# Attention phase: the state scan runs one block further ahead, with the tensor and vector engines' per-tick order rearranged to match

A Trainium2 kernel in raw Bass, reviewed for correctness before it was run.

## The reference

~~~python
import numpy as np
import jax
import jax.numpy as jnp
def _softmax(x, axis=-1):
    return jax.nn.softmax(x, axis=axis)
def _gelu(x):
    return jax.nn.gelu(x, approximate=True)
def _silu(x):
    return jax.nn.silu(x)
def _sigmoid(x):
    return jax.nn.sigmoid(x)
def _layernorm(x, axis=-1, eps=1e-05):
    m = jnp.mean(x, axis=axis, keepdims=True)
    v = jnp.var(x, axis=axis, keepdims=True)
    return (x - m) / jnp.sqrt(v + eps)
def _scatter_add(tgt, idx, src, axis=0):
    return tgt.at[idx].add(src)
def _segment_sum(src, seg, n):
    return jax.ops.segment_sum(src, seg, n)
kernel_name = 'mk_early_fusion_d1_tok_img256_r4_9b449a'
def setup_inputs(seed: int=0):
    np.random.seed(seed)
    _w = jnp.asarray
    def _rec_inputs():
        import jax
        import jax.numpy as jnp
        _rk = jax.random.key(seed)
        x = -0.000928989 + 1.00043 * jax.random.normal(jax.random.fold_in(_rk, 1), (128, 64, 64, 1), jnp.float32)
        txt = -0.0645857 + 1.41221 * jax.random.normal(jax.random.fold_in(_rk, 2), (128, 32, 64), jnp.float32)
        return (x, txt)
    x, txt = _rec_inputs()
    def _L0_tok_setup():
        import jax, jax.numpy as jnp
        import numpy as np
        L = 4
        M1 = 12
        M2 = 12
        BN_EPS = 1e-05
        def _fourier_layer(v, W1, W2):
            B, C, Sx, Sy = v.shape
            x_ft = jnp.fft.rfft2(v)
            out1 = jnp.einsum('bixy,ioxy->boxy', x_ft[:, :, :M1, :M2], W1)
            out2 = jnp.einsum('bixy,ioxy->boxy', x_ft[:, :, -M1:, :M2], W2)
            out_ft = jnp.zeros((B, C, Sx, Sy // 2 + 1), jnp.complex64)
            out_ft = out_ft.at[:, :, :M1, :M2].set(out1)
            out_ft = out_ft.at[:, :, Sx - M1:, :M2].set(out2)
            return jnp.fft.irfft2(out_ft, s=(Sx, Sy))
        key = jax.random.key(seed)
        ks = jax.random.split(key, 10)
        B, S, d_a, d_v, d_u = (16, 64, 3, 32, 1)
        return {'x': jax.random.normal(ks[0], (B, S, S, 1), jnp.float32), 'p_w': jax.random.normal(ks[1], (d_a, d_v), jnp.float32) * 0.3, 'p_b': jax.random.normal(ks[2], (d_v,), jnp.float32) * 0.1, 'fw1': jax.random.normal(ks[3], (L, d_v, d_v, M1, M2, 2), jnp.float32) * (1.0 / d_v), 'fw2': jax.random.normal(ks[4], (L, d_v, d_v, M1, M2, 2), jnp.float32) * (1.0 / d_v), 'w_w': jax.random.normal(ks[5], (L, d_v, d_v), jnp.float32) * (1.0 / np.sqrt(d_v)), 'w_b': jax.random.normal(ks[6], (L, d_v), jnp.float32) * 0.1, 'bn_g': jnp.ones((L, d_v), jnp.float32), 'bn_b': jnp.zeros((L, d_v), jnp.float32), 'q_w': jax.random.normal(ks[7], (d_v, d_u), jnp.float32) * 0.3, 'q_b': jax.random.normal(ks[8], (d_u,), jnp.float32) * 0.1}
    _L0_tok_all = _L0_tok_setup()
    _L0_tok_in = {k: v for k, v in _L0_tok_all.items() if k in ('p_w', 'p_b', 'fw1', 'fw2', 'w_w', 'w_b', 'bn_g', 'bn_b', 'q_w', 'q_b')}
    del _L0_tok_all
    def _L0_attn_setup():
        import jax, jax.numpy as jnp
        import numpy as np
        U_DECAY = 0.97
        X_DECAY = 0.97
        LN_EPS = 1e-05
        L1_EPS = 1e-12
        def _ln(x):
            m = jnp.mean(x, axis=-1, keepdims=True)
            v = jnp.mean((x - m) ** 2, axis=-1, keepdims=True)
            return (x - m) * jax.lax.rsqrt(v + LN_EPS)
        key = jax.random.key(seed)
        k0, k1, k2, k3 = jax.random.split(key, 4)
        B, T, d, n = (8, 64, 64, 256)
        embeddings = jax.random.normal(k0, (B, T, d), dtype=jnp.float32)
        E = jax.random.normal(k1, (d, n), dtype=jnp.float32) / n ** 0.5
        Dx = jax.random.normal(k2, (n, d), dtype=jnp.float32) / d ** 0.5
        Dy = jax.random.normal(k3, (n, d), dtype=jnp.float32) / d ** 0.5
        return {'embeddings': embeddings, 'E': E, 'Dx': Dx, 'Dy': Dy}
    _L0_attn_all = _L0_attn_setup()
    _L0_attn_in = {k: v for k, v in _L0_attn_all.items() if k in ('E', 'Dx', 'Dy')}
    del _L0_attn_all
    def _L0_ffn_setup():
        import jax, jax.numpy as jnp
        import numpy as np
        B, S, D, F, E, K = (8, 512, 64, 256, 8, 2)
        key = jax.random.key(seed)
        ks = jax.random.split(key, 10)
        s = 0.02
        return {'x': jax.random.normal(ks[0], (B, S, D), dtype=jnp.float32), 'Wr': jax.random.normal(ks[1], (D, E), dtype=jnp.float32) * s, 'W1s': jax.random.normal(ks[2], (D, F), dtype=jnp.float32) * s, 'b1s': jnp.zeros((F,), dtype=jnp.float32), 'W2s': jax.random.normal(ks[3], (F, D), dtype=jnp.float32) * s, 'b2s': jnp.zeros((D,), dtype=jnp.float32), 'W1p': jax.random.normal(ks[4], (E, D, F), dtype=jnp.float32) * s, 'b1p': jnp.zeros((E, F), dtype=jnp.float32), 'W2p': jax.random.normal(ks[5], (E, F, D), dtype=jnp.float32) * s, 'b2p': jnp.zeros((E, D), dtype=jnp.float32)}
    _L0_ffn_all = _L0_ffn_setup()
    _L0_ffn_in = {k: v for k, v in _L0_ffn_all.items() if k in ('Wr', 'W1s', 'b1s', 'W2s', 'b2s', 'W1p', 'b1p', 'W2p', 'b2p')}
    del _L0_ffn_all
    return {'x': x, 'txt': txt, 'L0_tok_p_w': _L0_tok_in['p_w'], 'L0_tok_p_b': _L0_tok_in['p_b'], 'L0_tok_fw1': _L0_tok_in['fw1'], 'L0_tok_fw2': _L0_tok_in['fw2'], 'L0_tok_w_w': _L0_tok_in['w_w'], 'L0_tok_w_b': _L0_tok_in['w_b'], 'L0_tok_bn_g': _L0_tok_in['bn_g'], 'L0_tok_bn_b': _L0_tok_in['bn_b'], 'L0_tok_q_w': _L0_tok_in['q_w'], 'L0_tok_q_b': _L0_tok_in['q_b'], 'L0_attn_E': _L0_attn_in['E'], 'L0_attn_Dx': _L0_attn_in['Dx'], 'L0_attn_Dy': _L0_attn_in['Dy'], 'L0_ffn_Wr': _L0_ffn_in['Wr'], 'L0_ffn_W1s': _L0_ffn_in['W1s'], 'L0_ffn_b1s': _L0_ffn_in['b1s'], 'L0_ffn_W2s': _L0_ffn_in['W2s'], 'L0_ffn_b2s': _L0_ffn_in['b2s'], 'L0_ffn_W1p': _L0_ffn_in['W1p'], 'L0_ffn_b1p': _L0_ffn_in['b1p'], 'L0_ffn_W2p': _L0_ffn_in['W2p'], 'L0_ffn_b2p': _L0_ffn_in['b2p']}
def reference(x, txt, L0_tok_p_w, L0_tok_p_b, L0_tok_fw1, L0_tok_fw2, L0_tok_w_w, L0_tok_w_b, L0_tok_bn_g, L0_tok_bn_b, L0_tok_q_w, L0_tok_q_b, L0_attn_E, L0_attn_Dx, L0_attn_Dy, L0_ffn_Wr, L0_ffn_W1s, L0_ffn_b1s, L0_ffn_W2s, L0_ffn_b2s, L0_ffn_W1p, L0_ffn_b1p, L0_ffn_W2p, L0_ffn_b2p):
    import jax
    import jax.numpy as jnp
    def _L0_tok_ref(x, p_w, p_b, fw1, fw2, w_w, w_b, bn_g, bn_b, q_w, q_b):
        import jax, jax.numpy as jnp
        import numpy as np
        L = 4
        M1 = 12
        M2 = 12
        BN_EPS = 1e-05
        def _fourier_layer(v, W1, W2):
            B, C, Sx, Sy = v.shape
            x_ft = jnp.fft.rfft2(v)
            out1 = jnp.einsum('bixy,ioxy->boxy', x_ft[:, :, :M1, :M2], W1)
            out2 = jnp.einsum('bixy,ioxy->boxy', x_ft[:, :, -M1:, :M2], W2)
            out_ft = jnp.zeros((B, C, Sx, Sy // 2 + 1), jnp.complex64)
            out_ft = out_ft.at[:, :, :M1, :M2].set(out1)
            out_ft = out_ft.at[:, :, Sx - M1:, :M2].set(out2)
            return jnp.fft.irfft2(out_ft, s=(Sx, Sy))
        B, Sx, Sy, _ = x.shape
        gx = jnp.broadcast_to(jnp.linspace(0.0, 1.0, Sx, dtype=jnp.float32)[None, :, None, None], (B, Sx, Sy, 1))
        gy = jnp.broadcast_to(jnp.linspace(0.0, 1.0, Sy, dtype=jnp.float32)[None, None, :, None], (B, Sx, Sy, 1))
        h = jnp.concatenate([x, gx, gy], axis=-1)
        v = h @ p_w + p_b
        v = jnp.transpose(v, (0, 3, 1, 2))
        for i in range(L):
            W1 = fw1[i, ..., 0] + 1j * fw1[i, ..., 1]
            W2 = fw2[i, ..., 0] + 1j * fw2[i, ..., 1]
            x1 = _fourier_layer(v, W1, W2)
            x2 = jnp.einsum('bcxy,cd->bdxy', v, w_w[i]) + w_b[i][None, :, None, None]
            v = x1 + x2
            mean = jnp.mean(v, axis=(0, 2, 3), keepdims=True)
            var = jnp.var(v, axis=(0, 2, 3), keepdims=True)
            v = (v - mean) * jax.lax.rsqrt(var + BN_EPS)
            v = v * bn_g[i][None, :, None, None] + bn_b[i][None, :, None, None]
            if i < L - 1:
                v = jax.nn.relu(v)
        out = jnp.einsum('bcxy,cu->bxyu', v, q_w) + q_b
        return jnp.squeeze(out)
    def _L0_attn_ref(embeddings, E, Dx, Dy):
        import jax, jax.numpy as jnp
        import numpy as np
        U_DECAY = 0.97
        X_DECAY = 0.97
        LN_EPS = 1e-05
        L1_EPS = 1e-12
        def _ln(x):
            m = jnp.mean(x, axis=-1, keepdims=True)
            v = jnp.mean((x - m) ** 2, axis=-1, keepdims=True)
            return (x - m) * jax.lax.rsqrt(v + LN_EPS)
        B, T, d = embeddings.shape
        n = E.shape[1]
        def step(carry, v_prev):
            x_state, rho = carry
            x_update = jax.nn.relu(v_prev @ Dx.T)
            x_t = X_DECAY * x_state + x_update
            x_t = x_t / jnp.maximum(jnp.sum(jnp.abs(x_t), axis=-1, keepdims=True), L1_EPS)
            a_star = jnp.einsum('bdn,bn->bd', rho, x_t)
            y_core = _ln(a_star) @ Dy.T
            y_t = jax.nn.relu(y_core) * jax.nn.relu(x_t)
            v_star = _ln(y_t @ E.T)
            rho_t = U_DECAY * rho + _ln(v_prev)[:, :, None] * x_t[:, None, :]
            return ((x_t, rho_t), v_star)
        x0 = jnp.zeros((B, n), dtype=embeddings.dtype)
        rho0 = jnp.zeros((B, d, n), dtype=embeddings.dtype)
        _, vs = jax.lax.scan(step, (x0, rho0), jnp.swapaxes(embeddings, 0, 1))
        return jnp.swapaxes(vs, 0, 1)
    def _L0_ffn_ref(x, Wr, W1s, b1s, W2s, b2s, W1p, b1p, W2p, b2p):
        import jax, jax.numpy as jnp
        import numpy as np
        B, S, D, F, E, K = (8, 512, 64, 256, 8, 2)
        gelu = lambda t: jax.nn.gelu(t, approximate=False)
        shared = gelu(x @ W1s + b1s) @ W2s + b2s
        rw = jax.nn.softmax(x @ Wr, axis=-1)
        topw, topi = jax.lax.top_k(rw, K)
        topw = topw / jnp.sum(topw, axis=-1, keepdims=True)
        mask = jnp.sum(jax.nn.one_hot(topi, E, dtype=topw.dtype) * topw[..., None], axis=-2)
        h = gelu(jnp.einsum('bsd,edf->bsef', x, W1p) + b1p)
        priv = jnp.einsum('bsef,efd->bsed', h, W2p) + b2p
        routed = jnp.einsum('bsed,bse->bsd', priv, mask)
        return shared + routed
    h = _L0_tok_ref(x, L0_tok_p_w, L0_tok_p_b, L0_tok_fw1, L0_tok_fw2, L0_tok_w_w, L0_tok_w_b, L0_tok_bn_g, L0_tok_bn_b, L0_tok_q_w, L0_tok_q_b)
    h = jnp.concatenate([h, txt], axis=1)
    h = h + _L0_attn_ref(_layernorm(h, axis=-1), L0_attn_E, L0_attn_Dx, L0_attn_Dy)
    h = h + _L0_ffn_ref(_layernorm(h, axis=-1), L0_ffn_Wr, L0_ffn_W1s, L0_ffn_b1s, L0_ffn_W2s, L0_ffn_b2s, L0_ffn_W1p, L0_ffn_b1p, L0_ffn_W2p, L0_ffn_b2p)
    return h
_drawn_inputs = setup_inputs
def setup_inputs(seed=0):
    import zlib
    import numpy as np
    out = dict(_drawn_inputs(seed))
    spreads = {'L0_tok_bn_g': (1.0, 0.2),
     'L0_tok_bn_b': (0.0, 0.1),
     'L0_ffn_b1s': (0.0, 0.8),
     'L0_ffn_b2s': (0.0, 0.1),
     'L0_ffn_b1p': (0.0, 0.8),
     'L0_ffn_b2p': (0.0, 0.1)}
    factors = {'L0_tok_p_b': 8.0,
     'L0_tok_w_b': 8.0,
     'L0_ffn_W1s': 3.651,
     'L0_ffn_W2s': 2.992,
     'L0_ffn_W1p': 5.174,
     'L0_ffn_W2p': 4.398}
    for name, (base, spread) in spreads.items():
        noise = np.random.default_rng([zlib.crc32(name.encode()), seed]).standard_normal(out[name].shape)
        drawn = base * np.exp(spread * noise) if base else spread * noise
        out[name] = jnp.asarray(drawn.astype(out[name].dtype))
    for name, factor in factors.items():
        out[name] = (out[name] * factor).astype(out[name].dtype)
    return out
~~~

## The kernel before

This version passed the check below.

Parts that the change does not touch are left out, as marked.

~~~python
from contextlib import ExitStack
import numpy as np
import concourse.bass as bass
from concourse import mybir
F32 = mybir.dt.float32
ALU = mybir.AluOpType
ACT = mybir.ActivationFunctionType
AX = mybir.AxisListType
P = 128
S = 64
C = 32
G = P // C
PX = S * S
M1 = M2 = 12
KX = 2 * M1
MODES = M1 * M2
HALF = MODES // 2
CH = 512
NCH = PX // CH
NB = 18
EPS = 1e-5
DECAY = 0.97
Y2, YZ, PAIR, DCZ = 0, 2 * NB + 1, 4 * NB + 2, 4 * NB + 13
ACC = DCZ + 2
def shape_constants():
# ... lines 26 to 33 left out
    dfty = np.stack([np.tile(row[32 * t:32 * t + 32], (4, 1)) for t in range(2)], 1)
# ... lines 35 to 41 left out
    idfty = np.tile(np.kron(np.eye(2), inv), (2, 1))
# ... lines 43 to 91 left out
    out = {
        "dfty": dfty, "dftx": dftx, "idftx": idftx.reshape(P, 2, 64), "idfty": idfty, "eye": np.eye(P),
        "groupsum": np.tile(np.eye(C), (4, 4)), "wtab": wtab / PX, "grid_px": px, "grid_ft": ft.reshape(2, 2, 3, 2, HALF),
# ... lines 95 to 117 left out
class Semaphores:
    def __init__(self, ctx, nc):
        def sem(name):
            return ctx.enter_context(nc.semaphore(name))
# ... lines 122 to 149 left out
        self.y_out1 = sem("y_out1")
        self.ix_done = sem("ix_done")
        self.s_ready = sem("s_ready")
        self.tt_done = sem("tt_done")
# ... lines 154 to 218 left out
PIECES = 8
# ... lines 220 to 237 left out
def image_phase(nc, sems, K, images, isp, fw, grid_mid):
    s = sems
    with ExitStack() as ctx:
        px = ctx.enter_context(nc.sbuf_tensor("im_u", [P, PX], F32))
        vt = ctx.enter_context(nc.sbuf_tensor("im_vt", [P, G, 1024], F32))
        at = ctx.enter_context(nc.sbuf_tensor("im_at", [P, 2, C, 32], F32))
        sp = ctx.enter_context(nc.sbuf_tensor("im_sp", [P, G, 32, 6], F32))
        flat = ctx.enter_context(nc.sbuf_tensor("im_flat", [P, PX], F32))
        mid = ctx.enter_context(nc.sbuf_tensor("im_mid", [P, 2, PX], F32))
        junk = ctx.enter_context(nc.sbuf_tensor("im_junk", [P, 2, PX], F32))
        ps = ctx.enter_context(nc.psum_tensor("im_ps", [P, 2, 4, CH], F32))
# ... lines 249 to 303 left out
def mix_phase(nc, sems, tag, K, B, xsp, ysp, par, layer, first, last, grid_ft):
    s = sems
    NP = 8
    PB = B // NP
    with ExitStack() as ctx:
        raw = ctx.enter_context(nc.sbuf_tensor(f"m_raw{tag}", [P, 2, 2, PB, HALF], F32))
        xm = ctx.enter_context(nc.sbuf_tensor(f"m_x{tag}", [P, 2, HALF, B], F32))
        yo = ctx.enter_context(nc.sbuf_tensor(f"m_y{tag}", [P, 2, B, 32], F32))
        yx = ctx.enter_context(nc.sbuf_tensor(f"m_yx{tag}", [P, 2, 2, CH], F32))
        junk = ctx.enter_context(nc.sbuf_tensor(f"m_j{tag}", [P, 4, CH], F32))
        zc = ctx.enter_context(nc.sbuf_tensor(f"m_z{tag}", [C, P], F32))
        yb = ctx.enter_context(nc.psum_tensor(f"m_py{tag}", [P, 2, 2, CH], F32))
        zb = ctx.enter_context(nc.psum_tensor(f"m_pz{tag}", [P, 2, 2, CH], F32))
# ... lines 317 to 505 left out
def norm_vector(nc, dve, s, K, B, n, first, scale_bias, w, t, st, ones, ps):
    ve = nc.vector
    scale, bias = scale_bias
    inv = 1.0 / (B * PX)
    c = Chain(dve, s.step)
# ... lines 511 to 545 left out
    c.then(ve.reciprocal(t[:, 12:13], t[:, 11:12]))
    c.then(ve.tensor_tensor(scale, t[:, 12:13], K["bn_g"][:, 0:1], ALU.mult))
    c.then(ve.scalar_tensor_tensor(out=t[:, 13:14], in0=t[:, 3:4], scalar=1.0 / PX, in1=K["w_b"][:, 0:1],
                                   op0=ALU.mult, op1=ALU.add))
    c.then(ve.tensor_tensor(t[:, 13:14], K["w_b"][:, 0:1], t[:, 13:14], ALU.subtract))
    c.then(ve.tensor_tensor(t[:, 13:14], t[:, 13:14], scale, ALU.mult))
    c.then(ve.tensor_tensor(bias, K["bn_b"][:, 0:1], t[:, 13:14], ALU.add))
    dve.sem_inc(s.aggr, 1)
# ... lines 554 to 583 left out
def field_phase(nc, sems, tag, K, V, ysp, xsp, n, images, fw, layer, scale_bias):
    s = sems
    first = images is not None
    scale, bias = scale_bias
    with ExitStack() as ctx:
        v = ctx.enter_context(nc.sbuf_tensor(f"p_v{tag}", [P, 2, 2, G, CH], F32))
        u = ctx.enter_context(nc.sbuf_tensor(f"p_u{tag}", [P, 2, 2, G, CH], F32))
        ysb = ctx.enter_context(nc.sbuf_tensor(f"p_y{tag}", [P, 2, 6, G, 32], F32))
        yt = ctx.enter_context(nc.sbuf_tensor(f"p_yt{tag}", [P, G, 6 * C], F32))
        st = ctx.enter_context(nc.sbuf_tensor(f"p_t{tag}", [P, 2, 32, C], F32))
        ps = ctx.enter_context(nc.psum_tensor(f"p_ps{tag}", [P, 2, 4, CH], F32))
        vt = ctx.enter_context(nc.sbuf_tensor(f"p_vt{tag}", [P, G, 1024], F32))
        at = ctx.enter_context(nc.sbuf_tensor(f"p_at{tag}", [P, 2, C, 32], F32))
        sp = ctx.enter_context(nc.sbuf_tensor(f"p_sp{tag}", [P, 2, G, 32, 6], F32))
        junk = ctx.enter_context(nc.sbuf_tensor(f"p_j{tag}", [P, 2, 2, CH], F32))
        n_w = ctx.enter_context(nc.sbuf_tensor(f"n_w{tag}", [P, ACC], F32))
        n_t = ctx.enter_context(nc.sbuf_tensor(f"n_t{tag}", [P, 16], F32))
        n_s = ctx.enter_context(nc.sbuf_tensor(f"n_s{tag}", [C, 8], F32))
        n_1 = ctx.enter_context(nc.sbuf_tensor(f"n_1{tag}", [P, P], F32))
# ... lines 603 to 674 left out
        def _(act):
            def evict(i, half):
                at_least(act, u_out[i % 2][half], 64 * (i // 2))
                for q in range(2):
                    act.wait_ge(s.um_done, 4 * i + 2 * half + q + 1)
                    nc.scalar.activation(u[:, i % 2, half, 2 * q:2 * q + 2, :], ps[:, i % 2, 2 * q:2 * q + 2, :],
                                         ACT.Relu, bias=bias, scale=scale).then_inc(s.uo_ready, 1)
            def squares(i, half):
                act.wait_ge(s.zq_done, 2 * i + half + 1)
# ... lines 684 to 698 left out
        def _(dve):
            ve = nc.vector
            def spectrum_turn(i):
                dve.wait_ge(y_in[i % 2], 16 * (i // 2) + 16)
                at_least(dve, s.ix_done, 2 * i)
                turn_spectrum(nc, yt, ysb[:, i % 2]).then_inc(s.yt_ready, 1)
            def inverse_turn(i, q):
                dve.wait_ge(s.ix_done, 2 * i + q + 1)
                if i >= 1:
                    dve.wait_ge(s.um_done, 4 * i - 1 + q)
# ... lines 709 to 748 left out
        def _(pe):
# ... lines 750 to 783 left out
            def spectrum(i, e):
# ... lines 785 to 787 left out
                for q in range(2):
                    inverse_x(nc, K, ps[:, 1 - e], yt, q).then_inc(s.ix_done, 1)
            def x_product(i, e, free=None):
                pe.wait_ge(s.a2_ready, 2 * i + 2)
# ... lines 792 to 829 left out
def project_phase(nc, sems, K, V, ysp, n, scale_bias, d, h_img):
    s = sems
    scale, bias = scale_bias
    B = G * n
    SETS = n // 4
    tiles = 6 + n
    with ExitStack() as ctx:
        def sb(name, shape):
            return ctx.enter_context(nc.sbuf_tensor("q_" + name, shape, F32))
# ... lines 839 to 848 left out
        ps = ctx.enter_context(nc.psum_tensor("q_ps", [P, 8, CH], F32))
# ... lines 850 to 878 left out
        def _(act):
# ... lines 880 to 882 left out
            act.wait_ge(s.aggr, 4)
            nc.scalar.activation(ysel[:, :, :], ymask[:, :, :], ACT.Identity, bias=q[:, 5:6], scale=q_s).then_inc(s.a_ready, 1)
            act.wait_ge(s.aggr, 5)
            nc.scalar.activation(zsel[:, :, :], zmask[:, :, :], ACT.Identity, bias=q[:, 5:6], scale=w_q).then_inc(s.a_ready, 1)
            act.wait_ge(s.hq_done, tiles)
            for half in range(2):
# ... lines 889 to 893 left out
        def _(dve):
# ... lines 895 to 901 left out
            dve.wait_ge(s.const_in, 128)
            ve.tensor_tensor(q_s, q_w, scale, ALU.mult).then_inc(s.aggr, 1)
            ve.tensor_tensor(q[:, 6:7], q_w, bias, ALU.mult).then_inc(s.tt_done, 1)
            dve.wait_ge(s.pw_done, 2)
# ... lines 906 to 909 left out
            for k in range(2):
                dve.wait_ge(s.ix_done, k + 1)
                ve.transpose(lines[:, k, :, :].rearrange("p b x -> p (b x)"),
                             ps[:, 2 + 2 * k:4 + 2 * k, :].rearrange("p k m -> p (k m)")).then_inc(s.st_done, 1)
# ... lines 914 to 921 left out
        def _(pe):
# ... lines 923 to 940 left out
            for k in range(2):
                for hb in range(2):
                    for t in range(2):
                        for r in range(2):
                            for b in (2 * k, 2 * k + 1):
# ... lines 946 to 948 left out
                                ins = nc.tensor.matmul(dst, idft[rows, r, t, :], rhs, start=(r == 0), stop=(r == 1),
                                                       skip_group_check=True)
                ins.then_inc(s.ix_done, 1)
            pe.wait_ge(s.st_done, 2)
            pe.wait_ge(s.a_ready, 2)
# ... lines 954 to 978 left out
def operator(nc, ctx, sems, d, h_img):
    B = d["x"].shape[0]
    n = B // G
    layers = d["w_w"].shape[0]
    def sb(name, shape):
        return ctx.enter_context(nc.sbuf_tensor("k_" + name, shape, F32))
    K = {
# ... lines 986 to 997 left out
    V = nc.dram_tensor("field", (n, P, PX), F32).ap()
    isp = nc.dram_tensor("image_spectrum", (2, 2, 2, B, HALF), F32).ap()
    xsp = nc.dram_tensor("x_spectrum", (P, 2, B, HALF), F32).ap()
    ysp = nc.dram_tensor("y_spectrum", (6, P, B, 32), F32).ap()
# ... lines 1002 to 1056 left out
def token_norm_phase(nc, sems, W, h_img, txt, d, le_dram):
    s = sems
    h = W["e"]
    T, B, D = h.shape
    halves = (slice(0, B // 2), slice(B // 2, B))
    with ExitStack() as ctx:
        le = ctx.enter_context(nc.sbuf_tensor("t_le", [T, B, D], F32))
        w = ctx.enter_context(nc.sbuf_tensor("t_w", [T, 6, B], F32))
        raw = ctx.enter_context(nc.sbuf_tensor("t_raw", [P, 2, 2, D], F32))
        rawe = ctx.enter_context(nc.sbuf_tensor("t_rawe", [D, 2, P], F32))
        ps = ctx.enter_context(nc.psum_tensor("t_ps", [P, 6, P], F32))
# ... lines 1068 to 1137 left out
def update_phase(nc, sems, W, usum):
    s = sems
    T, B, D = W["e"].shape
    n, HT, CT = B // 4, 2 * T, 4 * T
    with ExitStack() as ctx:
        dx = ctx.enter_context(nc.sbuf_tensor("up_dx", [P, 2 * P], F32))
        et = ctx.enter_context(nc.sbuf_tensor("up_et", [P, 2, HT], F32))
        row = ctx.enter_context(nc.sbuf_tensor("up_row", [P, n, T], F32))
        pt = [ctx.enter_context(nc.psum_tensor(f"up_t{b}", [P, CH], F32)) for b in range(2)]
        pu = [ctx.enter_context(nc.psum_tensor(f"up_u{b}", [P, CH], F32)) for b in range(4)]
        pr = [ctx.enter_context(nc.psum_tensor(f"up_r{b}", [P, CH], F32)) for b in range(2)]
# ... lines 1149 to 1223 left out
def decay_phase(nc, sems, usum, coef):
    s = sems
    B, T = usum.shape
    with ExitStack() as ctx:
        us = ctx.enter_context(nc.sbuf_tensor("d_us", [B, T], F32))
        sg = ctx.enter_context(nc.sbuf_tensor("d_sg", [B, T], F32))
        sm = ctx.enter_context(nc.sbuf_tensor("d_sm", [B, T], F32))
        cf = ctx.enter_context(nc.sbuf_tensor("d_cf", [B, 2, T], F32))
# ... lines 1232 to 1247 left out
                c.then(ve.scalar_tensor_tensor(out=sm[:, 1:T], in0=sg[:, 0:T - 1], scalar=DECAY, in1=us[:, 1:T],
                                               op0=ALU.mult, op1=ALU.add))
                c.then(ve.tensor_scalar(sg[:, :], sm[:, :], 1e12, 1.0, ALU.mult, ALU.min))
            c.then(ve.scalar_tensor_tensor(out=sm[:, 1:T], in0=sg[:, 0:T - 1], scalar=DECAY, in1=us[:, 1:T],
                                           op0=ALU.mult, op1=ALU.add))
            c.then(ve.tensor_scalar(sm[:, :], sm[:, :], 1e-12, None, ALU.max))
            c.then(ve.reciprocal(cf[:, 0, :], sm[:, :]))
            c.then(ve.tensor_scalar(cf[:, 1, :], cf[:, 0, :], DECAY, None, ALU.mult))
            c.then(ve.memset(cf[:, 1, 0:1], 0.0))
            dve.sem_inc(s.aggr, 1)
def ticks(eng, n, body):
    for k in range(4):
        body(k, k % 2, k // 2)
    if n > 6:
        with eng.Fori(2, n // 2 - 1) as m:
            body(2 * m, 0, m)
            body(2 * m + 1, 1, m)
    for k in range(max(4, n - 2), n + 2):
        body(k, k % 2, k // 2)
def attention_phase(nc, sems, W, h_img, txt, coef, le_dram, e2t_dram):
    s = sems
    T, B, D = W["e"].shape
    NB = 8
    n, HT, CT = B // NB, 4 * T, NB * T
    READ, VALUE, ROW = (slice(NB * j, NB * j + NB) for j in range(3))
    NORM = 8
    with ExitStack() as ctx:
        def sb(name, shape):
            return ctx.enter_context(nc.sbuf_tensor("at_" + name, shape, F32))
        cf = sb("cf", [P, 2, 2, CT])
        x = sb("x", [P, 2, 2, CT])
        hb = sb("h", [T, 2, NB, D])
        sc = sb("sc", [T, CT])
        la = sb("la", [T, NB, D])
        lat = sb("lat", [D, CT])
        y = sb("y", [P, 2, CT])
        vn = sb("vn", [T, NB, D])
        e2 = sb("e2", [T, NB, D])
        e2t = sb("e2t", [D, 2, CT])
        le = sb("le", [T, 2, NB, D])
        st = sb("st", [T, 3 * NB, 6])
        w = sb("w", [T, 2, 6, 3 * NB])
        ps_s = [ctx.enter_context(nc.psum_tensor(f"at_ps{b}", [T, CH], F32)) for b in range(2)]
        ps_a = ctx.enter_context(nc.psum_tensor("at_pa", [T, CH], F32))
        ps_t = [ctx.enter_context(nc.psum_tensor(f"at_pt{b}", [T, CH], F32)) for b in range(2)]
        ps_y = [ctx.enter_context(nc.psum_tensor(f"at_py{b}", [P, CH], F32)) for b in range(2)]
        ps_v = ctx.enter_context(nc.psum_tensor("at_pv", [T, CH], F32))
        logits = ps_t[1][:, HT:HT + 8 * NB]
        cf_in, h_in, le_in, e_out = [s.u_in0, s.u_in1], [s.y_in0, s.y_in1], [s.sp_out0, s.sp_out1], [s.u_out0, s.u_out1]
        block = ctx.enter_context(nc.Block())
        def valid(step):
            return not isinstance(step, int) or 0 <= step < n
        @block.sync
        def _(eng):
            hv = h_img.rearrange("(n a) g (t d) -> n t (a g) d", a=NB // G, d=D)
            tv = txt.rearrange("(n b) t d -> n t b d", b=NB)
            def body(k, par, r):
                if valid(k):
                    at_least(eng, s.bn_done, 2 * (k - 1))
                    for q in range(2):
                        eng.dma_start(cf[:, par, q, :], coef[q].rearrange("(n o b) t -> n o (b t)", o=1, b=NB)[k]
                                      .broadcast_to([P, CT])).then_inc(cf_in[par], 16)
                    at_least(eng, s.fx_done, k - 1)
                    eng.dma_start(le[:, par], le_dram[:, bass.ds(NB * k, NB), :]).then_inc(le_in[par], 16)
                j = k - 2
                if valid(j):
                    at_least(eng, s.uo_ready, j - 1)
                    eng.nop(nofuse=True)
                    at_least(eng, s.pw_done, 2 * (j - 1))
                    eng.nop(nofuse=True)
                    eng.dma_start(hb[0:S, par], hv[j]).then_inc(h_in[par], 16)
                    eng.dma_start(hb[S:T, par], tv[j]).then_inc(h_in[par], 16)
            ticks(eng, n, body)
        @block.gpsimd
        def _(pool):
            gp = nc.gpsimd
            def scale(j, par, r):
                pool.wait_ge(cf_in[par], 32 * r + 32)
                for q in range(2):
                    xq = W["x"][:, q, bass.ds(CT * j, CT)]
                    gp.tensor_tensor(xq, xq, cf[:, par, 0, :], ALU.mult).then_inc(s.a_ready, 1)
            def body(k, par, r):
                j = k - 2
                if valid(j):
                    pool.wait_ge(s.step, NORM * (k + 1))
                    at_least(pool, s.tt_done, 2 * j)
                    gp.tensor_tensor(e2[:, :, :], hb[:, par], spread_over(w[:, par, 0, ROW], D), ALU.subtract)\
                        .then_inc(s.pw_done, 1)
                    pool.wait_ge(s.pw_done, 2 * j + 1)
                    gp.tensor_tensor(e2[:, :, :], e2[:, :, :], spread_over(w[:, par, 5, ROW], D), ALU.mult)\
                        .then_inc(s.pw_done, 1)
                j = k - 1
                if valid(j):
                    pool.wait_ge(h_in[1 - par], 32 * (r + par))
                    pool.wait_ge(s.hq_done, 2 * j + 2)
                    gp.tensor_tensor(hb[:, 1 - par], hb[:, 1 - par], vn[:, :, :], ALU.add).then_inc(s.hq_ready, 1)
                if valid(k + 2):
                    scale(k + 2, par, r + 1)
            scale(0, 0, 0)
            scale(1, 1, 0)
            ticks(pool, n, body)
        @block.scalar
        def _(act):
            def body(k, par, r):
                act.wait_ge(s.aggr, k + 1)
                nc.scalar.activation(w[:, par, 4], w[:, par, 3], ACT.Sqrt).then_inc(s.act_step, 1)
                if valid(k):
                    at_least(act, s.mix_done, 4 * k)
                    for q in range(2):
                        act.wait_ge(s.t2_done, 2 * k + q + 1)
                        nc.scalar.copy(lat[:, HT * q:HT * q + HT], ps_t[q][0:D, 0:HT]).then_inc(s.a2_ready, 1)
                j = k - 2
                if valid(j):
                    act.wait_ge(s.hq_ready, j + 1)
                    nc.scalar.copy(W["h2"][:, bass.ds(NB * j, NB), :], hb[:, par]).then_inc(s.uo_ready, 1)
                    at_least(act, e_out[par], 16 * (r - 1))
                    for q in range(2):
                        act.wait_ge(s.tt_done, 2 * j + q + 1)
                        nc.scalar.copy(e2t[:, par, HT * q:HT * q + HT], ps_t[q][0:D, 0:HT]).then_inc(s.t_ready, 1)
                    act.wait_ge(s.t_ready, 2 * j + 2)
                    act.dma_start(e2t_dram[:, bass.ds(CT * j, CT)], e2t[:, par, :]).then_inc(e_out[par], 16)
                    act.wait_ge(s.um_done, j + 1)
                    nc.scalar.copy(W["gate"][:, bass.ds(NB * j, NB), :], logits.rearrange("p (b e) -> p b e", b=NB))\
                        .then_inc(s.sp_ready, 1)
            ticks(act, n, body)
            act.wait_ge(s.u_out0, 8 * n)
            act.wait_ge(s.u_out1, 8 * n)
        @block.vector
        def _(dve):
            ve = nc.vector
            def stats(src, cols):
                for b in range(NB):
                    ve.bn_stats(st[:, cols.start + b, :], src[:, b, :]).then_inc(s.st_done, 1)
            def stats_count(k):
                if isinstance(k, int) and (k == 0 or k >= n):
                    return NB if k == 0 else 3 * NB * n - NB * (n + 1 - k)
                return 3 * NB * k
            def norm(src, out, par, cols, sem, j):
                ve.tensor_tensor(out[:, :, :], src, spread_over(w[:, par, 0, cols], D), ALU.subtract).then_inc(sem, 1)
                dve.wait_ge(sem, 2 * j + 1)
                ve.tensor_tensor(out[:, :, :], out[:, :, :], spread_over(w[:, par, 5, cols], D), ALU.mult)\
                    .then_inc(sem, 1)
            def scan(j, par):
                for q in range(2):
                    dve.wait_ge(s.a_ready, 2 * j + q + 1)
                    at_least(dve, s.ix_done, j - 1)
                    ve.tensor_tensor_scan(x[:, par, q, :], cf[:, par, 1, :], W["x"][:, q, bass.ds(CT * j, CT)], 0.0,
                                          ALU.mult, ALU.add).then_inc(s.bn_done, 1)
            def decay_scores(j):
                decay = W["decay"][:, :].rearrange("s (o t) -> s o t", o=1).broadcast_to([T, 4, T])
                for q in range(2):
                    dve.wait_ge(s.fy_done, 2 * j + q + 1)
                    ve.tensor_tensor(sc[:, HT * q:HT * q + HT].rearrange("s (b t) -> s b t", b=4),
                                     ps_s[q][:, 0:HT].rearrange("s (b t) -> s b t", b=4), decay, ALU.mult)\
                        .then_inc(s.s_ready, 1)
            def outputs(k, par, q):
                for hh in range(2):
                    cols = slice(HT * hh, HT * hh + HT)
                    dve.wait_ge(s.mix_done, 4 * k + 2 * q + hh + 1)
                    ve.scalar_tensor_tensor(out=y[:, q, cols], in0=ps_y[hh][:, 0:HT], scalar=0.0,
                                            in1=x[:, par, q, cols], op0=ALU.max, op1=ALU.mult).then_inc(s.mix_low, 1)
            def body(k, par, r):
                if valid(k - 2):
                    dve.wait_ge(s.hq_ready, k - 1)
                    stats(hb[:, par], ROW)
                if valid(k):
                    dve.wait_ge(s.fx_done, k + 1)
                    stats(ps_a[:, :].rearrange("t (b d) -> t b d", b=NB), READ)
                if valid(k - 1):
                    dve.wait_ge(s.ix_done, k)
                    stats(ps_v[:, :].rearrange("t (b d) -> t b d", b=NB), VALUE)
                dve.wait_ge(s.st_done, stats_count(k))
                at_least(dve, s.pw_done, 2 * (k - 3))
                c = Chain(dve, s.step, NORM * k)
                norm_statistics(nc, c, st, w[:, par])
                dve.sem_inc(s.aggr, 1)
                dve.wait_ge(s.act_step, k + 1)
                c.then(ve.reciprocal(w[:, par, 5], w[:, par, 4]))
                assert c.n == NORM
                if valid(k):
                    norm(ps_a[:, :].rearrange("t (b d) -> t b d", b=NB), la, par, READ, s.vt_ready, k)
                if valid(k + 1):
                    scan(k + 1, 1 - par)
                j = k - 1
                if valid(j):
                    at_least(dve, s.hq_ready, j)
                    norm(ps_v[:, :].rearrange("t (b d) -> t b d", b=NB), vn, par, VALUE, s.hq_done, j)
                if valid(k):
                    outputs(k, par, 0)
                if valid(k + 1):
                    decay_scores(k + 1)
                if valid(k):
                    outputs(k, par, 1)
            ve.memset(st[:, :, :], 0.0).then_inc(s.w_fix, 1)
            ve.memset(w[:, :, :, :], 1.0).then_inc(s.w_fix, 1)
            dve.wait_ge(s.w_fix, 2)
            scan(0, 0)
            decay_scores(0)
            ticks(dve, n, body)
        @block.tensor
        def _(pe):
            def transposes(src, done):
                for q in range(2):
                    for b in range(4):
                        ins = nc.tensor.transpose(ps_t[q][0:D, T * b:T * b + T], src[:, 4 * q + b, :], W["eye"][0:T, 0:T])
                    ins.then_inc(done, 1)
            def scores(j, par):
                pe.wait_ge(s.bn_done, 2 * j + 2)
                at_least(pe, s.s_ready, 2 * j)
                for q in range(2):
                    for b in range(4):
                        t = HT * q + T * b
                        for half in range(2):
                            xb = x[:, par, half, t:t + T]
                            ins = nc.tensor.matmul(ps_s[q][:, T * b:T * b + T], xb, xb, start=(half == 0), stop=(half == 1))
                    ins.then_inc(s.fy_done, 1)
            def reads(j, par, r):
                pe.wait_ge(s.s_ready, 2 * j + 2)
                pe.wait_ge(le_in[par], 16 * r + 16)
                at_least(pe, s.vt_ready, 2 * j - 1)
                for b in range(NB):
                    ins = nc.tensor.matmul(ps_a[:, D * b:D * b + D], sc[:, T * b:T * b + T],
                                           le[:, par, b, :], start=True, stop=True)
                ins.then_inc(s.fx_done, 1)
            def body(k, par, r):
                j = k - 2
                if valid(k):
                    pe.wait_ge(s.vt_ready, 2 * k + 2)
                    at_least(pe, s.t_ready, 2 * (k - 2))
                    pe.nop(nofuse=True)
                    transposes(la, s.t2_done)
                    for hh in range(2):
                        pe.wait_ge(s.a2_ready, 2 * k + hh + 1)
                        at_least(pe, s.mix_low, 4 * k + hh - 1)
                        nc.tensor.matmul(ps_y[hh][:, 0:HT], W["DyT"][:, 0:P], lat[:, HT * hh:HT * hh + HT],
                                         start=True, stop=True).then_inc(s.mix_done, 1)
                if valid(k + 1):
                    scores(k + 1, 1 - par)
                if valid(k):
                    for hh in range(2):
                        pe.wait_ge(s.mix_low, 4 * k + hh + 1)
                        nc.tensor.matmul(ps_y[hh][:, 0:HT], W["DyT"][:, P:2 * P], lat[:, HT * hh:HT * hh + HT],
                                         start=True, stop=True).then_inc(s.mix_done, 1)
                if valid(j):
                    pe.wait_ge(s.pw_done, 2 * j + 2)
                    if valid(k):
                        pe.wait_ge(s.a2_ready, 2 * k + 2)
                    else:
                        at_least(pe, s.t_ready, 2 * j)
                    at_least(pe, s.sp_ready, j)
                    pe.nop(nofuse=True)
                    transposes(e2, s.tt_done)
                if valid(k + 1):
                    reads(k + 1, 1 - par, r + par)
                if valid(k):
                    pe.wait_ge(s.mix_low, 4 * k + 4)
                    at_least(pe, s.hq_done, 2 * k - 1)
                    for b in range(NB):
                        for q in range(2):
                            ins = nc.tensor.matmul(ps_v[:, D * b:D * b + D], y[:, q, T * b:T * b + T], W["ET"][:, q, :],
                                                   start=(q == 0), stop=(q == 1))
                    ins.then_inc(s.ix_done, 1)
                if valid(j):
                    pe.wait_ge(s.t_ready, 2 * j + 2)
                    for b in range(NB):
                        ins = nc.tensor.matmul(logits[:, 8 * b:8 * b + 8], e2t[:, par, T * b:T * b + T], W["Wr"][:, :],
                                               start=True, stop=True)
                    ins.then_inc(s.um_done, 1)
            scores(0, 0)
            reads(0, 0, 0)
            ticks(pe, n, body)
def gate_phase(nc, sems, W, d, gates):
    s = sems
    T, B, D = W["e"].shape
    E = 8
    with ExitStack() as ctx:
        def sb(name, shape):
            return ctx.enter_context(nc.sbuf_tensor("g_" + name, shape, F32))
        p, q, first, tmp = (sb(x, [T, B, E]) for x in ("p", "q", "first", "tmp"))
        m = sb("m", [T, 4, B])
        b2 = sb("b2", [P, 16, D])
        b2s = sb("b2s", [T, D])
        GB = B // 16
        mt = sb("mt", [P, GB, T])
        rank = sb("rank", [T, E])
        pt = [ctx.enter_context(nc.psum_tensor(f"g_pt{b}", [P, CH], F32)) for b in range(2)]
        pb = [ctx.enter_context(nc.psum_tensor(f"g_pb{b}", [T, CH], F32)) for b in range(4)]
        gate = W["gate"]
        block = ctx.enter_context(nc.Block())
        def per_token(j):
            return m[:, j, :].rearrange("p (n o) -> p n o", o=1).broadcast_to([T, B, E])
        def store_gates(eng, odd, done):
            for t in range(GB):
                eng.wait_ge(s.vt_ready, t + 1)
                for e in range(odd, E, 2):
                    eng.dma_start(gates[e, 16 * t:16 * t + 16, :], mt[e::E, t, :]).then_inc(done, 16)
            eng.wait_ge(done, 16 * GB * E // 2)
        @block.sync
        def _(eng):
            eng.dma_start(b2s[:, :], d["b2s"].rearrange("(o d) -> o d", o=1).broadcast_to([T, D])).then_inc(s.in_a, 16)
            eng.wait_ge(s.w_fix, 1)
            for b in range(16):
                eng.dma_start(b2[E * b:E * b + E, b, :], d["b2p"]).then_inc(s.w_in, 16)
            store_gates(eng, 0, s.y_out0)
        @block.gpsimd
        def _(pool):
            nc.gpsimd.memset(b2[:, :, :], 0.0).then_inc(s.w_fix, 1)
        @block.scalar
        def _(act):
            act.wait_ge(s.aggr, 1)
            nc.scalar.activation(p[:, :, :], q[:, :, :], ACT.Exp).then_inc(s.act_step, 1)
            store_gates(act, 1, s.y_out1)
        @block.tensor
        def _(pe):
            pe.wait_ge(s.w_in, 256)
            pe.wait_ge(s.aggr, 2)
            for t in range(B // 16):
                at_least(pe, s.vt_ready, t - 1)
                nc.tensor.transpose(pt[t % 2][:, 0:T], gate[:, 16 * t:16 * t + 16, :].rearrange("p b e -> p (b e)"),
                                    W["eye"][0:T, 0:T]).then_inc(s.tr_done, 1)
                pe.wait_ge(s.vt_ready, t + 1)
                at_least(pe, s.st_done, 2 * t - 2)
                for hh in range(2):
                    ins = nc.tensor.matmul(pb[2 * (t % 2) + hh][:, :], mt[:, t, :],
                                           b2[:, 8 * hh:8 * hh + 8, :].rearrange("p b d -> p (b d)"), start=True, stop=True)
                ins.then_inc(s.fx_done, 1)
        @block.vector
        def _(dve):
            ve = nc.vector
            c = Chain(dve, s.step)
            for e in range(E):
                c.then(ve.memset(rank[:, e:e + 1], float(E - e)))
            ranks = rank[:, :].rearrange("p (o e) -> p o e", o=1).broadcast_to([T, B, E])
            c.then(ve.tensor_reduce(m[:, 0, :], gate[:, :, :], AX.X, ALU.max))
            c.then(ve.tensor_tensor(q[:, :, :], gate[:, :, :], per_token(0), ALU.subtract))
            dve.sem_inc(s.aggr, 1)
# ... lines 1584 to 1616 left out
def expert_phase(nc, sems, W, d, out, e2t_dram, gates):
    s = sems
    T, B, D = W["e"].shape
    E, NB = 8, 4
    n, CT = B // NB, NB * T
    F = 2 * P
    TILES = 2 * (E + 1)
    with ExitStack() as ctx:
        def sb(name, shape, dt=F32):
            return ctx.enter_context(nc.sbuf_tensor("x_" + name, shape, dt))
# ... lines 1627 to 1635 left out
        ps_h = [ctx.enter_context(nc.psum_tensor(f"x_ph{b}", [P, CH], F32)) for b in range(4)]
        ps_e = [ctx.enter_context(nc.psum_tensor(f"x_pe{b}", [P, CH], F32)) for b in range(2)]
        ps_r = ctx.enter_context(nc.psum_tensor("x_pr", [T, CH], F32))
# ... lines 1639 to 1715 left out
        def _(pe):
            def hidden(i, par, r, e):
# ... lines 1718 to 1722 left out
                for half in range(2):
                    rows = slice(D * half, D * half + D)
                    nc.tensor.matmul(ps_h[(2 * par + 2 * e + half) % 4][:, 0:CT], w1[rows, e, P * half:P * half + P],
                                     et[rows, par, :], start=True, stop=True).then_inc(s.fy_done, 1)
            def outputs(i, par, e):
                if e == 0:
                    pe.wait_ge(s.a_ready, TILES * i + 2)
# ... lines 1730 to 1744 left out
            def body(i, par, r, last):
                later = not (isinstance(i, int) and i == 0)
                for e in range(E + 1):
                    hidden(i, par, r, e)
                    if e >= 2:
                        outputs(i, par, e - 2)
                    elif later:
                        outputs(i - 1, 1 - par, E + e - 1)
                    if e == 4 and later:
                        turn(i - 1)
                if last:
                    outputs(i, par, E - 1)
                    outputs(i, par, E)
                    turn(i)
            pe.wait_ge(s.w_tmp, 16 * 11)
# ... lines 1760 to 1762 left out
def tokens(nc, ctx, sems, d, h_img, out):
    B, L, D = d["txt"].shape
    T = S + L
    def sb(name, shape, c=ctx):
        return c.enter_context(nc.sbuf_tensor("w_" + name, shape, F32))
    usum = nc.dram_tensor("update_sums", (B, T), F32).ap()
    coef = nc.dram_tensor("state_coefficients", (2, B, T), F32).ap()
    le_dram = nc.dram_tensor("normed_rows", (T, B, D), F32).ap()
    e2t_dram = nc.dram_tensor("expert_inputs", (D, B * T), F32).ap()
    gates = nc.dram_tensor("expert_weights", (8, B, T), F32).ap()
    W = {"gate": sb("gate", [T, B, 8]), "Wr": sb("Wr", [D, 8]), "eye": sb("eye", [P, P]), "h2": sb("h2", [T, B, D])}
# ... lines 1774 to 1797 left out
def program(nc, d, out):
    B = d["x"].shape[0]
    h_img = nc.dram_tensor("image_rows", (B // G, G, PX), F32).ap()
# ... lines 1801 to 1805 left out
INPUTS = ("x", "txt", "L0_tok_p_w", "L0_tok_p_b", "L0_tok_fw1", "L0_tok_fw2", "L0_tok_w_w", "L0_tok_w_b", "L0_tok_bn_g",
          "L0_tok_bn_b", "L0_tok_q_w", "L0_tok_q_b", "L0_attn_E", "L0_attn_Dx", "L0_attn_Dy", "L0_ffn_Wr", "L0_ffn_W1s",
          "L0_ffn_b1s", "L0_ffn_W2s", "L0_ffn_b2s", "L0_ffn_W1p", "L0_ffn_b1p", "L0_ffn_W2p", "L0_ffn_b2p")
def kernel(**inputs):
# ... lines 1810 to 1814 left out
    B, L, D = inputs["txt"].shape
    consts = {**shape_constants(), **token_constants(S + L, D)}
    named += [("const_" + n, n, a) for n, a in consts.items()]
    for full, short, a in named:
        a = np.ascontiguousarray(a)
        arrays[f"in_{full}_dram"] = a
        d[short] = nc.dram_tensor(f"in_{full}_dram", a.shape, mybir.dt.from_np(a.dtype), kind="ExternalInput").ap()
    out = nc.dram_tensor("out_0_dram", (B, S + L, D), F32, kind="ExternalOutput").ap()
# ... lines 1823 to 1826 left out
~~~

## The change

The change deepens the software pipeline of `attention_phase`. The GpSimd product `scale(k + 2)` moves to the start of its tick, and the vector engine scans block `k + 2` at the end of tick `k`, with blocks 0 and 1 scanned in the prologue. The state `x` of block `k + 1` is then ready when a tick begins, so TensorE issues `scores(k + 1)` first and `reads(k + 1)` between the two `ps_y` halves. VectorE runs `decay_scores` ahead of the output products, so that neither engine idles waiting for the other.

~~~diff
--- before.py
+++ after.py
@@ -1326,8 +1326,10 @@
                 for q in range(2):
                     xq = W["x"][:, q, bass.ds(CT * j, CT)]
                     gp.tensor_tensor(xq, xq, cf[:, par, 0, :], ALU.mult).then_inc(s.a_ready, 1)
             def body(k, par, r):
+                if valid(k + 2):
+                    scale(k + 2, par, r + 1)
                 j = k - 2
                 if valid(j):
                     pool.wait_ge(s.step, NORM * (k + 1))
                     at_least(pool, s.tt_done, 2 * j)
@@ -1340,10 +1342,8 @@
                 if valid(j):
                     pool.wait_ge(h_in[1 - par], 32 * (r + par))
                     pool.wait_ge(s.hq_done, 2 * j + 2)
                     gp.tensor_tensor(hb[:, 1 - par], hb[:, 1 - par], vn[:, :, :], ALU.add).then_inc(s.hq_ready, 1)
-                if valid(k + 2):
-                    scale(k + 2, par, r + 1)
             scale(0, 0, 0)
             scale(1, 1, 0)
             ticks(pool, n, body)
         @block.scalar
@@ -1389,9 +1389,8 @@
                     .then_inc(sem, 1)
             def scan(j, par):
                 for q in range(2):
                     dve.wait_ge(s.a_ready, 2 * j + q + 1)
-                    at_least(dve, s.ix_done, j - 1)
                     ve.tensor_tensor_scan(x[:, par, q, :], cf[:, par, 1, :], W["x"][:, q, bass.ds(CT * j, CT)], 0.0,
                                           ALU.mult, ALU.add).then_inc(s.bn_done, 1)
             def decay_scores(j):
                 decay = W["decay"][:, :].rearrange("s (o t) -> s o t", o=1).broadcast_to([T, 4, T])
@@ -1425,24 +1424,24 @@
                 c.then(ve.reciprocal(w[:, par, 5], w[:, par, 4]))
                 assert c.n == NORM
                 if valid(k):
                     norm(ps_a[:, :].rearrange("t (b d) -> t b d", b=NB), la, par, READ, s.vt_ready, k)
-                if valid(k + 1):
-                    scan(k + 1, 1 - par)
                 j = k - 1
                 if valid(j):
                     at_least(dve, s.hq_ready, j)
                     norm(ps_v[:, :].rearrange("t (b d) -> t b d", b=NB), vn, par, VALUE, s.hq_done, j)
-                if valid(k):
-                    outputs(k, par, 0)
                 if valid(k + 1):
                     decay_scores(k + 1)
                 if valid(k):
+                    outputs(k, par, 0)
                     outputs(k, par, 1)
+                if valid(k + 2):
+                    scan(k + 2, par)
             ve.memset(st[:, :, :], 0.0).then_inc(s.w_fix, 1)
             ve.memset(w[:, :, :, :], 1.0).then_inc(s.w_fix, 1)
             dve.wait_ge(s.w_fix, 2)
             scan(0, 0)
+            scan(1, 1)
             decay_scores(0)
             ticks(dve, n, body)
         @block.tensor
         def _(pe):
@@ -1470,8 +1469,10 @@
                                            le[:, par, b, :], start=True, stop=True)
                 ins.then_inc(s.fx_done, 1)
             def body(k, par, r):
                 j = k - 2
+                if valid(k + 1):
+                    scores(k + 1, 1 - par)
                 if valid(k):
                     pe.wait_ge(s.vt_ready, 2 * k + 2)
                     at_least(pe, s.t_ready, 2 * (k - 2))
                     pe.nop(nofuse=True)
@@ -1481,9 +1482,9 @@
                         at_least(pe, s.mix_low, 4 * k + hh - 1)
                         nc.tensor.matmul(ps_y[hh][:, 0:HT], W["DyT"][:, 0:P], lat[:, HT * hh:HT * hh + HT],
                                          start=True, stop=True).then_inc(s.mix_done, 1)
                 if valid(k + 1):
-                    scores(k + 1, 1 - par)
+                    reads(k + 1, 1 - par, r + par)
                 if valid(k):
                     for hh in range(2):
                         pe.wait_ge(s.mix_low, 4 * k + hh + 1)
                         nc.tensor.matmul(ps_y[hh][:, 0:HT], W["DyT"][:, P:2 * P], lat[:, HT * hh:HT * hh + HT],
@@ -1496,10 +1497,8 @@
                         at_least(pe, s.t_ready, 2 * j)
                     at_least(pe, s.sp_ready, j)
                     pe.nop(nofuse=True)
                     transposes(e2, s.tt_done)
-                if valid(k + 1):
-                    reads(k + 1, 1 - par, r + par)
                 if valid(k):
                     pe.wait_ge(s.mix_low, 4 * k + 4)
                     at_least(pe, s.hq_done, 2 * k - 1)
                     for b in range(NB):
~~~

## The check

The check is the build for the chip, then a run in the instruction-level simulator with its race detector on. The run must end, and the outputs must be finite and agree with the reference within bounds. The ways it can end:

A. it passes
B. a data race: two accesses to the same memory (SBUF, PSUM or DRAM) that nothing orders, a PSUM bank conflict among them
C. a semaphore race: a wait that different increments can meet, or an increment or clear that is not ordered with a wait and can change what the wait sees
D. deadlock or hang: instructions wait on each other for ever, whether the build finds the cycle, the simulator stops, or the run times out
E. NaN or inf turns up in an output or on the way
F. wrong values: finite, but they differ from the reference by more than the check allows
G. a read of memory that was never written or still holds another tile's data, or an access out of bounds
H. the build refuses the kernel: no space, an operand or instruction that the hardware rules do not allow, or a check of the builder such as low-precision accumulation
I. the chip stops the program with an error

## The review, before the run

With T=96, B=128, D=64: n=16, HT=384, CT=768. Ticks 0..3 are unrolled, 4..13 run in the `Fori`, and 14..17 are unrolled.

**Coverage and counts.** Scans are 0 and 1 in the prologue and `k + 2` for k=0..13, so blocks 0..15 are each scanned once, in order. `bn_done` therefore still reaches 2j+2 after scan j. `scale` keeps its order, and `cf_in[par] >= 32*(r+1)+32` is the right count for block k+2.

**`x[par]`, two slots, the place of least trust.** `scan(k + 2, par)` overwrites the state of block k.
- `scores(k)` on TensorE read it. `decay_scores(k)` in tick k-1 waited for `fy_done`, so that pair is ordered.
- `outputs(k, par, 0)` read half 0. TensorE waits on `mix_low` 4k+1 and 4k+2 before giving `mix_done` 4k+3 and 4k+4, which `outputs(k, par, 1)` waits for. Half 0 is therefore ordered by semaphores.
- `outputs(k, par, 1)` reads half 1, and scan q=1 then writes it. The only wait before the scan is `a_ready`, which comes from GpSimd and does not depend on `mix_low` 4k+3 or 4k+4.
- The removed `at_least(dve, s.ix_done, j - 1)` used to cover these reads, though in the old position the tick's own `ix_done` wait already implied it.
- What remains is a read followed by a write on one in-order engine, with scan q=0 in between. The Trainium skill's VectorE page says the next op does not start until the pipe has emptied; its measured same-engine failures are reads after writes. The values are safe. Only a detector that wants a semaphore even for this pair would object.

**`cf[par]`.** The load for k+2 waits for `bn_done >= 2*(k+1)`, so scans 0..k are finished. The read by `scale(k)` precedes `scan(k)` through `a_ready`. Safe.

**`ps_s`.** `scores(k+1)` at the head of tick k waits for `bn_done >= 2k+4` (scan k+1, end of DVE tick k-1) and `s_ready >= 2k+2` (`decay_scores(k)` finished). Safe.

**`sc`, `ps_a`, `le`.**
- `decay_scores(k+1)` follows the tick's `fx_done >= k+1` wait, so `reads(k)` is finished with `sc`.
- The earlier `reads(k+1)` waits for `s_ready >= 2k+4` and for `vt_ready`. TensorE has already waited for 2k+2, so VectorE has left `ps_a`.
- `le` is reloaded only after `fx_done`. Safe.

**`y`, `ps_y`, `ps_v`, `lat`, `ps_t`.** Their waits are unchanged. The phase uses 2+1+2+2+1 = 8 banks, one per tensor. `reads` falls between two complete `ps_y` groups and writes another bank. The order of `transposes(la)` against the logits copy still goes through `act_step` and `vt_ready`.

**Deadlock.** GpSimd tick k now blocks first on cf(k+2).
- SP must finish tick k+1: `uo_ready >= k-2` (ACT tick k-1), `pw_done >= 2(k-2)` (GpSimd tick k-1) and `fx_done >= k` (TensorE tick k-2).
- It then needs `bn_done >= 2k+2`, which is scan k at the end of DVE tick k-2. None of these need GpSimd tick k.
- VectorE tick k: `decay_scores(k+1)` needs `scores(k+1)`, first in TensorE tick k, which needs a scan from DVE tick k-1.
- `reads(k+1)` needs `decay_scores(k+1)`, now ahead of the outputs; the second `ps_y` halves then need `outputs(k, par, 0)`.
- Start: `scores(1)` needs scan 1, whose cf(1) load has no effective wait. Tail: invalid blocks skip both producers and consumers. No cycle found.

**Semaphores.** `a_ready`, `bn_done`, `s_ready` and `mix_low` each keep one incrementing engine, and every wait is a threshold on a rising count.

**Build and numerics.** Arithmetic, shapes and dtypes are the same. The new loop offset is `CT*(k+2)`, which `scale` already uses, and no instruction gathers more waits than before.

Chances: A 60, B 31, C 2, D 3, E 0.5, F 1, G 0.5, H 1.5, I 0.5.

Forecast: A

## The result

The version failed with a data race.

~~~text
RaceCondition: Single-core race (core 0)
WRITE(at_x) without proper synchronization with prior op READ(at_x) which is DVE instruction #2102, but this WRITE is only synchronized with DVE instructions through #2101.
Prior Instruction I-15276 : DVE TensorScalarPtr wait:S[mix_done]>=3 out=[dt.float32@at_y_set+768:[[1536, 128], [1, 384]]] in=[dt.float32@at_py0_set:[[512, 128], [1, 384]], 0, dt.float32@at_x_set+768:[[3072, 128], [1, 384]]] op0=AluOpType.max reverse0=False op1=AluOpType.mult reverse1=False apply_transpose=False is_tensor_scalar_addr=False is_scalar_tensor_tensor=True is_tensor_tensor_scan=False negate_second_output=False  update:S[mix_low]++1
Current Instruction I-15282 : DVE TensorScalarPtr wait:S[a_ready]>=6 out=[dt.float32@at_x_set+768:[[3072, 128], [1, 768]]] in=[dt.float32@at_cf_set+768:[[3072, 128], [1, 768]], 0, dt.float32@w_x_set+13824:[[24576, 128], [1, 768]]] op0=AluOpType.mult reverse0=False op1=AluOpType.add reverse1=False apply_transpose=False is_tensor_scalar_addr=False is_scalar_tensor_tensor=True is_tensor_tensor_scan=True negate_second_output=False  update:S[bn_done]++1
~~~

## The repair

A later version passed the same check. Against the failing version:

~~~diff
--- before.py
+++ after.py
@@ -1384,18 +1384,19 @@
                 return 3 * NB * k
             def norm(src, out, par, cols, sem, j):
                 ve.tensor_tensor(out[:, :, :], src, spread_over(w[:, par, 0, cols], D), ALU.subtract).then_inc(sem, 1)
                 dve.wait_ge(sem, 2 * j + 1)
                 ve.tensor_tensor(out[:, :, :], out[:, :, :], spread_over(w[:, par, 5, cols], D), ALU.mult)\
                     .then_inc(sem, 1)
             def scan(j, par):
                 for q in range(2):
                     dve.wait_ge(s.a_ready, 2 * j + q + 1)
+                    at_least(dve, s.mix_low, 4 * (j - 1))
                     ve.tensor_tensor_scan(x[:, par, q, :], cf[:, par, 1, :], W["x"][:, q, bass.ds(CT * j, CT)], 0.0,
                                           ALU.mult, ALU.add).then_inc(s.bn_done, 1)
             def decay_scores(j):
                 decay = W["decay"][:, :].rearrange("s (o t) -> s o t", o=1).broadcast_to([T, 4, T])
                 for q in range(2):
                     dve.wait_ge(s.fy_done, 2 * j + q + 1)
                     ve.tensor_tensor(sc[:, HT * q:HT * q + HT].rearrange("s (b t) -> s b t", b=4),
                                      ps_s[q][:, 0:HT].rearrange("s (b t) -> s b t", b=4), decay, ALU.mult)\
                         .then_inc(s.s_ready, 1)
~~~

## Why

The race is on `x`, the two-slot state tile, in the vector engine's own stream. The failing version puts `scan(k + 2, par)` at the end of tick k. That scan overwrites the slot of block k directly after `outputs(k, par, 1)` has read it.

**Placing the message.** `x` is `[P, 2, 2, CT]` with CT = 768, so `at_x_set+768` is par 0, half q=1.
- The write waits for `a_ready>=6`. From `2 * j + q + 1` with q=1 this gives j=2, and the `w_x` offset 13824 = 12288 + 2·768 agrees. It is `scan(2, 0)`, called in tick 0.
- The read waits for `mix_done>=3`. From `4 * k + 2 * q + hh + 1` this gives k=0, q=1, hh=0. It reads columns 0..383 of the same half.

**What ordered the write.** Two waits could order it.
- `dve.wait_ge(s.a_ready, 2 * j + q + 1)` is met by GpSimd. GpSimd waited for the `cf` load of block 2, which waited for `bn_done` 2, that is `scan(0, 0)`. This says nothing about tick 0's output products.
- The `mix_done` waits inside `outputs(0, 0, 1)` reach up to 4. TensorE gives the fourth after `mix_low` 2, the second product of `outputs(0, 0, 0)`.

The four products of the tick are consecutive vector instructions. If the third is #2102, the second is #2101, exactly where the tool says the synchronisation stops. No wait before the scan asks for `mix_low` 3 or 4. Half 0 is ordered, which is why the message concerns q=1.

**Why the earlier version passed.** There `scan(k + 1, 1 - par)` ran in tick k and overwrote block k-1. By then the vector engine had waited for `ix_done` k, before the VALUE statistics. TensorE raises that count only after `pe.wait_ge(s.mix_low, 4 * k + 4)` of tick k-1, so all four products of block k-1 were known to be finished.

The move took the scan out from behind that wait. The change also deleted `at_least(dve, s.ix_done, j - 1)`. At the new place, j = k+2, it would have asked for `ix_done` k+1, which TensorE raises after `mix_low` 4k+4. Keeping the line should therefore also have ordered the pair, at the price of waiting for the `ps_v` matmuls (not run).

**The repair.** It is one line, `at_least(dve, s.mix_low, 4 * (j - 1))`. With j = k+2 the value is 4k+4, the count after all four products of block k. For j=0 and j=1 the value is -4 and 0, so the prologue scans are not held up.

The vector engine thus waits for its own reads to complete before overwriting their source. That is a real ordering in the program, not a way around the check. Only the q=1 scan lacked it. The line asks for the same value before each half, so the second asking adds nothing to the first.

The repaired version passed. The new order of `scores`, `reads`, `scale` and `decay_scores` was left in place, so it was not at fault. The runs do not show whether the unordered version would have given wrong values.

## On a chip

Harm is not shown, and nothing here measures this case: the Trainium skill's VectorE page gives stale results for same-engine reads after writes, and this is a write after a read. By the code, the second half-1 product and the q=0 scan lie between the reported read and the write, on an engine that the skill describes as strict FIFO. The tool message itself shows only that the checker objects.

## The review in hindsight

The review named the cause and chose another letter. It found that before the scan "The only wait before the scan is `a_ready`, which comes from GpSimd and does not depend on `mix_low` 4k+3 or 4k+4", and that half 1 was the exposed half. That is the pair in the message.

The step that went wrong is the weight given to "The values are safe. Only a detector that wants a semaphore even for this pair would object." The check runs with a race detector, so safe values could not settle the matter. The review saw the risk and gave B 31, but the forecast took program order on one engine to count as an order.

The support was also read too far. The same VectorE page says that an op that is not held starts earlier and that the drain is not a fence for data visibility. Every operand here starts at partition 0, so nothing in the page's rule holds these instructions.

The code gave a hint. Before the change this very read and write were covered by a semaphore chain, `ix_done` after `mix_low` 4k+4. The review noted that the deleted `at_least(dve, s.ix_done, j - 1)` was redundant in the old position. It did not work out that in the new position the line would have asked for k+1 and been the only cover.

## What to carry to other kernels

When an instruction moves earlier in its own engine's stream, list each semaphore wait it now precedes and recompute what every remaining wait proves, with numbers. Under this race detector, program order on the vector engine did not order this write after a read of the same bytes; a wait on a semaphore that the reads raise, here the engine's own count, did. A wait that is redundant where an instruction stands may be the only protection where it is moved to, so evaluate it at the new place before deleting it.
